# A change to a kernel

A Trainium2 kernel in raw Bass. Each change is traced through the code before it is run; then its result is given, and at the end why.

## The inputs

From the reference program:

~~~python
kernel_name = 'mk_decoder_preln_d4_seqx_r8_42da43'
~~~

The reference program's inputs, by name, type and shape:

~~~text
x: float32 [128, 64, 128]
ctx_1024: float32 [128, 64, 128]
mask_Bx1xSxS2_bf0: bool [128, 1, 64, 64]
L0_attn_Wq: float32 [128, 128]
L0_attn_Wk: float32 [128, 128]
L0_attn_Wv: float32 [128, 128]
L0_attn_Wo: float32 [128, 128]
L0_attn_bo: float32 [128]
L0_attn_Aq: float32 [16, 128]
L0_attn_Bq: float32 [128, 16]
L0_attn_Ak: float32 [16, 128]
L0_attn_Bk: float32 [128, 16]
L0_attn_Av: float32 [16, 128]
L0_attn_Bv: float32 [128, 16]
L0_attn_Ao: float32 [16, 128]
L0_attn_Bo: float32 [128, 16]
L0_xattn_w_q: float32 [128, 128]
L0_xattn_b_q: float32 [128]
L0_xattn_w_k: float32 [128, 128]
L0_xattn_b_k: float32 [128]
L0_xattn_w_v: float32 [128, 128]
L0_xattn_b_v: float32 [128]
L0_xattn_w_o: float32 [128, 128]
L0_xattn_b_o: float32 [128]
L0_ffn_gate_weight: float32 [64, 128]
L0_ffn_e_bias: float32 [64]
L0_ffn_w1: float32 [64, 64, 128]
L0_ffn_w2: float32 [64, 128, 64]
L0_ffn_w3: float32 [64, 64, 128]
L0_ffn_shared_gate: float32 [128, 128]
L0_ffn_shared_up: float32 [128, 128]
L0_ffn_shared_down: float32 [128, 128]
L1_attn_qkv_w: float32 [384, 128]
L1_attn_qkv_b: float32 [384]
L1_attn_proj_w: float32 [128, 128]
L1_attn_proj_b: float32 [128]
L1_attn_rel_pos_emb: float32 [255, 128]
L1_xattn_Wq: float32 [128, 128]
L1_xattn_bq: float32 [128]
L1_xattn_Wk: float32 [128, 128]
L1_xattn_bk: float32 [128]
L1_xattn_Wv: float32 [128, 128]
L1_xattn_bv: float32 [128]
L1_xattn_gamma: float32 [128]
L1_xattn_beta: float32 [128]
L1_ffn_w_gate: float32 [512, 128]
L1_ffn_w_up: float32 [512, 128]
L1_ffn_w_down: float32 [128, 512]
L2_attn_wq: float32 [128, 128]
L2_attn_wk: float32 [32, 128]
L2_attn_wv: float32 [32, 128]
L2_attn_wo: float32 [128, 128]
L2_xattn_wq: float32 [128, 128]
L2_xattn_wk: float32 [128, 128]
L2_xattn_wv: float32 [128, 128]
L2_xattn_wo: float32 [128, 128]
L2_xattn_bo: float32 [128]
L2_ffn_gate_w: float32 [16, 128]
L2_ffn_up_w: float32 [16, 512, 128]
L2_ffn_up_b: float32 [16, 512]
L2_ffn_gw: float32 [16, 512, 128]
L2_ffn_gb: float32 [16, 512]
L2_ffn_down_w: float32 [16, 128, 512]
L2_ffn_down_b: float32 [16, 128]
L2_ffn_sh_gate_w: float32 [256, 128]
L2_ffn_sh_up_w: float32 [256, 128]
L2_ffn_sh_down_w: float32 [128, 256]
L3_attn_Wq: float32 [128, 128]
L3_attn_bq: float32 [128]
L3_attn_Wk: float32 [8, 128]
L3_attn_Wv: float32 [8, 128]
L3_attn_bv: float32 [8]
L3_attn_Wo: float32 [128, 128]
L3_attn_bo: float32 [128]
L3_xattn_wq_w: float32 [128, 128]
L3_xattn_wq_b: float32 [128]
L3_xattn_wk_w: float32 [128, 128]
L3_xattn_wk_b: float32 [128]
L3_xattn_wv_w: float32 [128, 128]
L3_xattn_wv_b: float32 [128]
L3_xattn_wo_w: float32 [128, 128]
L3_xattn_wo_b: float32 [128]
L3_xattn_ln_g: float32 [128]
L3_xattn_ln_b: float32 [128]
L3_ffn_Wq: float32 [128, 128]
L3_ffn_Wk: float32 [128, 128]
L3_ffn_Wv: float32 [128, 128]
L3_ffn_Wo: float32 [128, 128]
L3_ffn_g1: float32 [128]
L3_ffn_b1: float32 [128]
L3_ffn_g2: float32 [128]
L3_ffn_b2: float32 [128]
L3_ffn_Wg: float32 [128, 8]
L3_ffn_W1: float32 [8, 128, 64]
L3_ffn_W2: float32 [8, 64, 128]
~~~

## The kernel

This version passes the check below. Parts that the changes do not touch are left out, as marked.

~~~python
from contextlib import ExitStack, contextmanager
import numpy as np
import concourse.bass as bass
from concourse import mybir
F32 = mybir.dt.float32
U8 = mybir.dt.uint8
U32 = mybir.dt.uint32
I32 = mybir.dt.int32
BF16 = mybir.dt.bfloat16
ALU = mybir.AluOpType
ACT = mybir.ActivationFunctionType
AX = mybir.AxisListType
P = 128
D = 128
S = 64
B = 128
T = B * S
TILES = T // P
QUADS = TILES // 4
QW = 4 * P
# ... lines 21 to 50 left out
def lasting_semaphores(k, new):
# ... lines 52 to 59 left out
    k.f_xn = new("f_xn")
    k.f_xT_psum = new("f_xT_psum")
    k.f_xT = new("f_xT")
# ... lines 63 to 85 left out
    k.b_xq_done = new("b_xq_done")
    k.b_xr_done = new("b_xr_done")
    k.b_pause_h = new("b_pause_h")
    k.b_pause_x = new("b_pause_x")
    k.f_neg = new("f_neg")
    k.f_nmr = new("f_nmr")
    k.b_scaled = new("b_scaled")
    k.b_down = new("b_down")
    k.b_hscaled = new("b_hscaled")
    k.b_res = new("b_res")
    k.b_gate = new("b_gate")
    k.b_xT = new("b_xT")
    k.b_hT = new("b_hT")
    k.bit_loaded = new("bit_loaded")
def dense_moe_semaphores(k, new):
    k.m_chain = new("m_chain")
    k.m_gate = new("m_gate")
    k.m_less = new("m_less")
    k.m_exp = new("m_exp")
    k.m_hidden = new("m_hidden")
    k.m_hT_psum = new("m_hT_psum")
    k.m_h_done = new("m_h_done")
    k.m_held = new("m_held")
    k.m_down = new("m_down")
    k.m_res = new("m_res")
    k.m_hT = new("m_hT")
def routed_semaphores(k, new):
    k.x_out_ready = [new("x_out0"), new("x_out1")]
    k.w_out_ready = [new("w_out0"), new("w_out1")]
    k.score_ready = new("score_ready")
    k.f_neg = new("f_neg")
    k.f_nmr = new("f_nmr")
    k.sig_ready = new("sig_ready")
    k.down_ready = new("down_ready")
    k.gated_ready = new("gated_ready")
    k.up_ready = new("up_ready")
    k.hidden_ready = new("hidden_ready")
    k.res_ready = new("res_ready")
    k.gate_ready = new("gate_ready")
    k.logit_ready = new("logit_ready")
    k.spill_ready = new("spill_ready")
    k.zero_ready = new("zero_ready")
    k.counts_out = new("counts_out")
    k.row64_ready = new("row64_ready")
    k.cum_ready = [new("cum0"), new("cum1")]
    k.step_done = new("step_done")
    k.cols_done = new("cols_done")
    k.shift_done = new("shift_done")
    k.ends_le = new("ends_le")
    k.row_psum = new("row_psum")
    k.row_cmp = new("row_cmp")
    k.row_tile = new("row_tile")
    k.row_sum = new("row_sum")
    k.tokenchain_ready = new("tokenchain_ready")
    k.reload_ready = new("reload_ready")
    k.pause_gather = new("pause_gather")
    k.pause_add = new("pause_add")
def small_experts_semaphores(k, new):
    k.r_chain = new("r_chain")
    k.r_group = new("r_group")
    k.r_selected = new("r_selected")
    k.r_w_raw = new("r_w_raw")
    k.r_cum = new("r_cum")
    k.r_cum_psum = new("r_cum_psum")
    k.e_y = new("e_y")
    k.e_index = new("e_index")
    k.e_xT_psum = new("e_xT_psum")
    k.e_col = new("e_col")
    k.e_scaled = new("e_scaled")
    k.e_added = new("e_added")
    k.e_sindex = new("e_sindex")
    k.e_sig = new("e_sig")
    k.e_gated = new("e_gated")
    k.e_h3 = new("e_h3")
    k.e_hid = new("e_hid")
    k.e_xT = new("e_xT")
    k.e_h1 = new("e_h1")
    k.e_w_ready = [new(f"e_w{b}") for b in range(4)]
    k.e_x_ready = [new(f"e_x{b}") for b in range(4)]
def large_experts_semaphores(k, new):
# ... lines 166 to 171 stand in the diff
    k.c_psum = new("c_psum")
    k.c_chain2 = new("c_chain2")
    k.c_total = new("c_total")
    k.g_biased = new("g_biased")
    k.g_index = new("g_index")
    k.g_xT_psum = new("g_xT_psum")
    k.g_col = new("g_col")
    k.g_scaled = new("g_scaled")
    k.g_added = [new("g_added0"), new("g_added1")]
    k.g_sindex = new("g_sindex")
    k.g_y = new("g_y")
    k.g_silu = new("g_silu")
    k.g_up = new("g_up")
    k.g_hid = new("g_hid")
    k.g_xT = new("g_xT")
    k.g_gate = new("g_gate")
    k.g_w_ready = [new("g_w0"), new("g_w1")]
    k.g_x_ready = [new("g_x0"), new("g_x1")]
class Kernel:
    pass
@contextmanager
def phase(k, *makers):
    handles = []
    k.phases += 1
    def new(name):
        handles.append(k.nc.alloc_semaphore(name=f"{name}_phase{k.phases}"))
        return handles[-1]
    for semaphores in makers:
        semaphores(k, new)
    yield
    k.nc.clear_and_free_semaphores(handles)
    k.nc.all_engine_barrier()
def tile_pipeline(eng, step, depth, count=TILES, unroll=2):
    lead = -(-depth // unroll) * unroll
    rounds = count // unroll
    for it in range(lead):
        step(it, it % unroll, count)
    with eng.Fori(lead // unroll, rounds) as group:
        for u in range(unroll):
            step(unroll * group + u, u, None)
    for it in range(unroll * rounds, count + depth - 1):
        step(it, it % unroll, count)
def ends_free(it, par):
    return it - par + 2
def active(it, back, ends):
    return ends is None or 0 <= it - back < ends
def positive(value):
    return not isinstance(value, int) or value > 0
NB = 3
CHAINS = [["L0_attn", "L0_xattn"], ["L1_attn", "L1_xattn"], ["L2_attn", "L2_xattn"], ["L3_attn", "L3_xattn", "L3_ffn"]]
def signals(name):
    names = ["mv_part", "mean_done", "mv_done", "var_done", "rstd_done", "nmr_done", "xn_done", "kT_done", "xT_done",
             "kblock_done", "first_rows", "s2_psum", "exp_done", "v_done", "o_psum", "on_done"]
    if name in CROSS:
        names += ["ctx_loaded", "loads_passed"]
    if name != "L1_xattn":
        names += ["oT_done", "y_read"]
    if name != "L3_xattn":
        names += ["low_rows", "s1_psum", "mT_done", "max_raw", "max_rest", "max_done", "inv_done"]
    if name in OUT_BIAS or name in POST_NORM:
        names += ["bias_done"]
    if name in POST_NORM:
        names += ["held_done", "post_mv_part", "post_mean_done", "post_mv_done", "post_var_done", "post_rstd_done",
                  "post_nmr_done", "post_scaled", "post_gained", "post_done"]
    if name == "L1_xattn":
        names += ["guard_pause", "v_raw", "v_high_done", "v_low_done", "guard_done", "max_guarded", "sum_done", "z_stored", "z_loaded",
                  "post_sum"]
    if name == "L3_xattn":
        names += ["mask_done"]
    if name == "L3_ffn":
        names += ["pre_mv_part", "pre_mv_done", "pre_var_done", "pre_rstd_done", "pre_held"]
    return names
PRENORM = 2
def depth_of(name):
    return {"L1_xattn": 12, "L3_xattn": 10}.get(name, 8)
def mix_back(name):
    return 6 if name == "L1_xattn" else 5
def post_back(name):
    return {"L1_xattn": 9, "L3_xattn": 7}[name]
def upto(it, back, ends, count=TILES):
# ... lines 252 to 320 left out
        for it in range(at, self.total + (depth or depth_of(self.names[-1])) - 1):
            step(it, it % NB)
def after(eng, c, signal, it, back, each=1):
# ... lines 324 to 331 left out
def moment(name, signal, it, back, later=0):
# ... lines 333 to 372 left out
        tile_pipeline(sp, step, depth_of(name), unroll=NB)
# ... lines 374 to 376 left out
def attention_pool(k, pool, c):
    nc = k.nc
    def step(it, par):
# ... lines 380 to 446 left out
        if norm is not None:
            name, xt = norm.name, stream_of(k, norm.name)[:, norm.columns()]
            after(pool, c, "held_done" if name == "L1_xattn" else "xn_done", it, 1)
            if name in POST_NORM:
                kept = k.held[:, norm.columns()]
# ... lines 452 to 459 left out
def stream_of(k, name):
    return k.held if name == "L3_ffn" else k.x
# ... lines 462 to 474 left out
def attention_pe(k, pe, c):
# ... lines 476 to 479 left out
    def add_rows(part, bank, keys, bk):
        if part.name == "L1_attn":
            pick, table = k.ident, (k.relposT if keys else k.relpos)[:, 512 * bk:512 * bk + 512]
# ... lines 483 to 522 left out
    def mix(part, buf, hh):
        for u in range(2):
            h = 8 * u + hh
            at = head_pos(h // GH, h % GH)
            for b in range(2):
                r = 1 - b if part.softmax and u else b
                rows = slice(S * r, S * r + S)
                mm = nc.tensor.matmul(k.ps_o[S * b:S * b + S, u, S * hh:S * hh + S],
                                      k.probT[rows, buf, at:at + S],
# ... lines 532 to 534 left out
    def step(it, par):
# ... lines 536 to 543 left out
        mm = None
# ... lines 545 to 557 left out
        if turn is not None:
            after(pe, c, "on_done", it, 6)
            mm = nc.tensor.transpose(k.ps_oT, k.o[:, b6, :], k.ident)
        if mm is not None:
            mm.then_inc(c.yv_psum, 1)
        mm = None
# ... lines 564 to 585 left out
        if norm is not None:
            after(pe, c, "xn_done", it, 1)
            mm = nc.tensor.transpose(k.ps_xT, k.xn[:, b1, :], k.ident)
# ... lines 589 to 634 left out
def attention_act(k, act, c):
    nc = k.nc
    def step(it, par):
# ... lines 638 to 642 left out
        if turn is not None:
# ... lines 644 to 647 left out
            nc.scalar.activation(k.oT[:, b6, :], k.ps_oT, ACT.Copy).then_inc(turn.did["oT_done"], 1)
        if value is not None and value.name not in VALUE_BIAS:
# ... lines 650 to 652 left out
            nc.scalar.activation(values(k, b3), heads_of(k.ps_v), ACT.Copy).then_inc(value.did["v_done"], 1)
        if norm is not None or project is not None or soft is not None:
            act.wait_ge(c.front_psum, c.fronts(it))
        if soft is not None:
            nc.scalar.activation(k.mT[:, b4, :], k.ps_mT, ACT.Copy).then_inc(soft.did["mT_done"], 1)
        if norm is not None:
# ... lines 659 to 663 left out
            else:
                if not norm.cross:
                    nc.scalar.activation(k.xnT[:, b1, P:P + S], k.ps_xT[:, 0:S], ACT.Copy)
                nc.scalar.activation(k.xnT[:, b1, 0:P], k.ps_xT, ACT.Copy).then_inc(norm.did["xT_done"], 1)
        if project is not None:
# ... lines 669 to 671 left out
            else:
                nc.scalar.activation(k.qT[:, b2, :], k.ps_q, ACT.Copy)
# ... lines 674 to 676 left out
            else:
                nc.scalar.activation(k.kT[:, b2, :], k.ps_k, ACT.Copy).then_inc(project.did["kT_done"], 1)
        if start is not None:
# ... lines 680 to 684 left out
            if start.name == "L1_xattn":
                nc.scalar.activation(k.held[:, start.columns()], k.x[:, start.columns()], ACT.Identity,
                                     scale=k.rstd[:, par, 0:1], bias=k.nmr[:, par, 0:1]).then_inc(start.did["held_done"], 1)
        if plain is not None:
            after(act, c, "o_psum", it, 5)
            nc.scalar.activation(k.o[:, b5, :].rearrange("p (u h d) -> p u h d", u=2, d=HD),
                                 mixed(k)[:, :, :, 0:HD], ACT.Copy).then_inc(plain.did["on_done"], 1)
# ... lines 692 to 697 left out
        if soft is not None:
            after(act, c, "s2_psum", it, 4)
            nc.scalar.activation(k.probT[:, b4, :], k.s2.rearrange("p c n -> p (c n)"), ACT.Exp).then_inc(
                soft.did["guard_done" if soft.name == "L1_xattn" else "exp_done"], 1)
    c.run(act, step)
def attention_dve(k, dve, c):
    nc = k.nc
    def post_sums(part, back, it, par):
        name, buf = part.name, (par - back) % NB
        post, kept = k.post[:, buf, :], k.held[:, part.columns()]
# ... lines 708 to 723 left out
    def joint_sums(start, part, back, it, par):
# ... lines 725 to 728 left out
        nc.vector.tensor_tensor(post, k.z[:, par, :], k.held[:, part.columns()], ALU.add).then_inc(part.did["post_sum"], 1)
# ... lines 730 to 753 left out
    def step(it, par):
# ... lines 755 to 762 left out
        if early is not None:
            buf = (par + PRENORM - 1) % NB
            after(dve, c, "pre_rstd_done", it, 1 - PRENORM)
            nc.vector.tensor_scalar(k.held[:, early.columns()], k.x[:, early.columns()], k.pre[:, buf, 0:1],
# ... lines 767 to 781 left out
        if value is not None and value.name in VALUE_BIAS:
# ... lines 783 to 815 left out
        if guard is not None:
            after(dve, c, "guard_done", it, 5)
            nc.vector.tensor_scalar(k.probT[:, b5, :], k.probT[:, b5, :], 0.0, None,
# ... lines 819 to 850 left out
        if plain is not None:
# ... lines 852 to 857 left out
            nc.vector.tensor_tensor(k.probT[:, b4, :].rearrange("p (h s) -> p h s", h=HEADS),
# ... lines 859 to 889 left out
        self.before, self.length, self.passed = tile * length, length, 0
# ... lines 891 to 897 left out
def bitlinear_weights(k, ps):
    nc = k.nc
    with nc.Block() as block:
# ... lines 901 to 904 left out
        def _(dve):
# ... lines 906 to 911 left out
            nc.vector.tensor_copy(k.ident_bf[:, :], k.ident).then_inc(k.bw_sum, 1)
# ... lines 913 to 948 left out
def quad_moments(k, dve, m, stream, it, par):
    nc, g = k.nc, m * TILES + 4 * it
    if positive(it - 1):
        dve.wait_ge(k.f_xn, g - 4)
# ... lines 953 to 958 left out
def bitlinear_pass(k, ps, m):
# ... lines 960 to 968 left out
    with nc.Block() as block:
# ... lines 970 to 993 left out
        def _(dve):
            def step(it, par, ends):
# ... lines 996 to 1004 left out
                if active(it, 1, ends):
# ... lines 1006 to 1008 left out
                    dve.wait_ge(k.f_xn, m * TILES + 4 * t + 4)
# ... lines 1010 to 1046 left out
        def _(pe):
# ... lines 1048 to 1063 left out
            def step(it, par, ends):
# ... lines 1065 to 1084 left out
                if active(it, 1, ends):
# ... lines 1086 to 1089 left out
                    for q in range(4):
                        mm = nc.tensor.transpose(ps[:, 4, 0:QW // 2].bitcast(BF16)[:, q * P:(q + 1) * P],
# ... lines 1092 to 1095 left out
        def _(act):
            def step(it, par, ends):
# ... lines 1098 to 1113 left out
                if active(it, 3, ends):
                    t = it - 3
                    for q in range(4):
# ... lines 1117 to 1119 left out
                        nc.scalar.activation(k.b_hqT[:, q, :], ps[:, [5, 7][q % 2], 0:INNER // 2].bitcast(BF16),
                                             ACT.Copy).then_inc(k.b_hT, 1)
                if active(it, 0, ends):
# ... lines 1123 to 1125 left out
                    nc.scalar.activation(k.pause_act[:, 0:1], k.eps[:, 0:1], ACT.Copy)
                    for q in range(4):
                        nc.scalar.activation(k.b_xn[:, par, q * P:(q + 1) * P], k.x[:, bass.ds((4 * it + q) * P, P)],
                                             ACT.Identity, scale=k.q_rstd[:, par, q:q + 1],
                                             bias=k.q_nmr[:, par, q:q + 1]).then_inc(k.f_xn, 1)
                if active(it, 1, ends):
# ... lines 1132 to 1135 left out
                    nc.scalar.activation(k.b_xqT[:, b, :], ps[:, 4, 0:QW // 2].bitcast(BF16), ACT.Copy).then_inc(k.b_xT, 1)
# ... lines 1137 to 1139 left out
def dense_moe_pass(k, ps, m):
    nc = k.nc
    GL = 15
    front = k.tf(m) * TILES
    def hT_bank(q):
        return ps[:, 4 + q % 2, :]
    with nc.Block() as block:
        @block.sync
        def _(sp):
            def step(it, par, ends):
                if active(it, 2, ends):
                    t = it - 2
                    sp.wait_ge(k.m_res, t + 1)
                    sp.dma_start(k.d["out"][bass.ds(t * QW, QW), :].rearrange("(q p) c -> p q c", p=P),
                                 k.x[:, bass.ds(t * QW, QW)].rearrange("p (q c) -> p q c", q=4)).then_inc(k.stored, 16)
# ... lines 1155 to 1163 left out
        def _(dve):
# ... lines 1165 to 1207 left out
            def step(it, par, ends):
                if active(it, 0, ends):
                    quad_stats(k, dve, m, k.held, it, par)
                if active(it, 0, ends):
                    if positive(front + 4 * it - 4):
                        dve.wait_ge(k.f_xT_psum, front + 4 * it - 4)
                    quad_norm(k, dve, m, k.held, it, par, k.q_xn[:, par, :])
# ... lines 1215 to 1226 left out
                if active(it, 2, ends):
                    t = it - 2
                    xt = k.x[:, bass.ds(t * QW, QW)]
                    nc.vector.tensor_tensor(xt, xt, k.held[:, bass.ds(t * QW, QW)], ALU.add).then_inc(k.m_held, 1)
# ... lines 1231 to 1235 left out
        def _(pe):
            def transposes(t, q):
# ... lines 1238 to 1240 left out
                for c in range(4):
                    mm = nc.tensor.transpose(hT_bank(q)[:, c * P:(c + 1) * P], k.m_h[q][:, c * P:(c + 1) * P], k.ident)
# ... lines 1243 to 1251 left out
            def step(it, par, ends):
                if active(it, 1, ends):
                    t, b = it - 1, 1 - par
                    pe.wait_ge(k.f_xT, front + 4 * t + 4)
                    for q in range(4):
                        mm = nc.tensor.matmul(ps[:, 7, ME * q:ME * (q + 1)], k.q_xnT[:, b, q * P:(q + 1) * P],
                                              k.moe_gate[:, :], start=True, stop=True)
                    mm.then_inc(k.m_gate, 1)
                    for q in range(4):
                        if positive(4 * t + q - 3):
                            pe.wait_ge(k.m_h_done, 4 * t + q - 3)
                        nc.tensor.matmul(ps[:, q, :], k.q_xnT[:, b, q * P:(q + 1) * P], k.moe_w1[:, :], start=True,
                                         stop=True).then_inc(k.m_hidden, 1)
                if active(it, 0, ends):
                    pe.wait_ge(k.f_xn, m * TILES + 4 * it + 4)
                    if positive(front + 4 * it):
                        pe.wait_ge(k.f_xT, front + 4 * it)
                    if positive(GL * (it - 1) + 1):
                        pe.wait_ge(k.m_chain, GL * (it - 1) + 1)
                    for q in range(4):
                        mm = nc.tensor.transpose(ps[:, 7, q * P:(q + 1) * P], k.q_xn[:, par, q * P:(q + 1) * P], k.ident)
                    mm.then_inc(k.f_xT_psum, 4)
# ... lines 1274 to 1282 left out
        def _(act):
            def step(it, par, ends):
# ... lines 1285 to 1288 left out
                if active(it, 0, ends):
                    act.wait_ge(k.f_xT_psum, front + 4 * it + 4)
                    if positive(4 * (it - 1)):
                        act.wait_ge(k.m_hidden, 4 * (it - 1))
                    nc.scalar.activation(k.q_xnT[:, par, :], ps[:, 7, :], ACT.Identity, scale=k.norm_cols[:, 2:3],
                                         bias=k.norm_cols[:, 3:4]).then_inc(k.f_xT, 4)
                if active(it, 2, ends):
                    t = it - 2
                    for q in range(4):
# ... lines 1298 to 1300 left out
                        nc.scalar.activation(k.m_hTs[q], hT_bank(q), ACT.Copy).then_inc(k.m_hT, 1)
            tile_pipeline(act, step, 3, count=QUADS)
class Routed:
    def __init__(self, name, experts, blocks, shared, scratch):
        self.name = name
        self.E = experts
# ... lines 1307 to 1311 left out
def quad_stats(k, dve, m, stream, it, par):
    nc, g = k.nc, m * TILES + 4 * it
    if positive(g - 4):
        dve.wait_ge(k.f_xn, g - 4)
# ... lines 1316 to 1324 left out
def quad_pool(k, pool, m, it, par):
    nc, g = k.nc, m * TILES + 4 * it
    pool.wait_ge(k.f_var, g + 4)
    if positive(g - 4):
        pool.wait_ge(k.f_xn, g - 4)
    nc.gpsimd.tensor_tensor(k.q_rstd[:, par, :], k.q_vareps[:, par, :], k.half_power[:, 0:1].broadcast_to([P, 4]),
                            ALU.pow).then_inc(k.f_rstd, 4)
def quad_norm(k, dve, m, stream, it, par, out):
    nc, g = k.nc, m * TILES + 4 * it
    dve.wait_ge(k.f_rstd, g + 4)
    for q in range(4):
        nc.vector.tensor_scalar(out[:, q * P:(q + 1) * P], stream[:, bass.ds((4 * it + q) * P, P)],
                                k.q_meanvar[:, par, q, 0:1], k.q_rstd[:, par, q:q + 1], ALU.subtract,
                                ALU.mult).then_inc(k.f_xn, 1)
def route_pass(k, ps, m, r):
    nc = k.nc
    E = r.E
    CL = 56
    GL = 1
    front = k.tf(m) * TILES
# ... lines 1345 to 1347 left out
    with nc.Block() as block:
        @block.gpsimd
        def _(pool):
# ... lines 1351 to 1366 left out
            def groups(t, b):
                pool.wait_ge(k.score_ready, t + 1)
                if positive(t - 1):
                    pool.wait_ge(k.r_chain, CL * (t - 1))
                nc.gpsimd.tensor_tensor(by_tile(k.r_sfc2[:, b, :]), by_tile(k.r_score[:, b, :]),
                                        k.e_bias[:, :].rearrange("p (o e) -> p o e", o=1).broadcast_to([P, 4, E]),
                                        ALU.add).then_inc(k.r_group, 1)
            def weigh(t, b):
                pool.wait_ge(k.r_selected, t + 1)
                if positive(8 * (t - b)):
                    pool.wait_ge(k.w_out_ready[b], 8 * (t - b))
                nc.gpsimd.tensor_tensor(k.r_w[:, b, :], k.r_score[:, b, :], k.r_sel[:, b, :],
# ... lines 1379 to 1388 left out
        def _(sp):
            def step(it, par, ends):
                if active(it, 1, ends):
                    t, b = it - 1, 1 - par
                    rows = r.table[bass.ds(4 * t * P, 4 * P), :].rearrange("(q p) c -> p q c", p=P)
                    sp.wait_ge(k.f_xn, m * TILES + 4 * t + 4)
                    sp.dma_start(rows[:, :, 0:D], k.q_xn[:, b, :].rearrange("p (q c) -> p q c", q=4)
                                 ).then_inc(k.x_out_ready[b], 16)
                if active(it, 2, ends):
# ... lines 1398 to 1400 left out
                    sp.dma_start(rows[:, :, D:D + E], k.r_w[:, b, 0:4 * E].rearrange("p (q e) -> p q e", q=4)
                                 ).then_inc(k.w_out_ready[b], 16)
                if active(it, 3, ends):
                    sp.wait_ge(k.res_ready, it - 2)
                    sp.dma_start(k.x_dram[bass.ds((it - 3) * QW, QW), :].rearrange("(q p) c -> p q c", p=P),
                                 k.x[:, bass.ds((it - 3) * QW, QW)].rearrange("p (q c) -> p q c", q=4)
# ... lines 1407 to 1409 left out
            for b in range(2):
                sp.wait_ge(k.x_out_ready[b], 8 * QUADS)
                sp.wait_ge(k.w_out_ready[b], 8 * QUADS)
        @block.vector
        def _(dve):
            nc.vector.memset(k.r_carry[:, :], 0.0).then_inc(k.r_cum, 1)
            def stats(it, par):
                g = m * TILES + 4 * it
                if positive(it - 1):
                    dve.wait_ge(k.f_xn, g - 4)
# ... lines 1420 to 1430 left out
            def residual(t):
                dve.wait_ge(k.down_ready, t + 1)
                xt = k.x[:, bass.ds(t * QW, QW)]
                nc.vector.tensor_tensor(xt, xt, ps[:, 6, :], ALU.add).then_inc(k.res_ready, 1)
            def route(t, b):
# ... lines 1436 to 1473 left out
                for q in range(4):
                    nc.vector.max(k.r_top[:, 8 * q:8 * q + 8], sfc[:, E * q:E * (q + 1)]).then_inc(k.r_chain, 1)
# ... lines 1476 to 1478 left out
                for q in range(4):
                    nc.vector.match_replace(left[:, E * q:E * (q + 1)], k.r_top[:, 8 * q:8 * q + 8],
                                            sfc[:, E * q:E * (q + 1)], LOWEST).then_inc(k.r_chain, 1)
# ... lines 1482 to 1494 left out
                nc.vector.scalar_tensor_tensor(by_tile(w), by_tile(w), ROUTE_SCALE,
                                               k.r_sum[:, 4:8].rearrange("p (q o) -> p q o", o=1).broadcast_to([P, 4, E]),
# ... lines 1497 to 1507 left out
        def _(pe):
            def step(it, par, ends):
                if active(it, 1, ends):
                    t, b = it - 1, 1 - par
                    xT = k.q_xnT[:, b, :]
                    pe.wait_ge(k.f_xT, front + 4 * t + 4)
                    if positive(t):
                        pe.wait_ge(k.score_ready, t)
                    for q in range(4):
                        mm = nc.tensor.matmul(ps[:, 4, E * q:E * (q + 1)], xT[:, q * P:(q + 1) * P], k.router[r.name][:, :],
                                              start=True, stop=True)
                    mm.then_inc(k.logit_ready, 1)
                if active(it, 3, ends):
                    t, b = it - 3, 1 - par
                    pe.wait_ge(k.r_selected, t + 1)
                    pe.wait_ge(k.r_cum, 2 * t + 1)
                    for q in range(4):
                        mm = nc.tensor.matmul(ps[0:E, 5, q * P:QW], k.r_sel[:, b, E * q:E * (q + 1)],
                                              k.consts[:, C_UPPER:C_UPPER + QW - q * P], start=q == 0, stop=q == 3,
                                              skip_group_check=True)
                    mm.then_inc(k.r_cum_psum, 1)
                if active(it, 0, ends):
                    pe.wait_ge(k.f_xn, m * TILES + 4 * it + 4)
                    if positive(front + 4 * it):
                        pe.wait_ge(k.f_xT, front + 4 * it)
                    for q in range(4):
                        mm = nc.tensor.transpose(ps[:, 7, q * P:(q + 1) * P], k.q_xn[:, par, q * P:(q + 1) * P], k.ident)
                    mm.then_inc(k.f_xT_psum, 4)
                if active(it, 2, ends):
                    t, b = it - 2, par
                    pe.wait_ge(k.hidden_ready, t + 1)
                    if positive(t):
                        pe.wait_ge(k.res_ready, t)
                    for q in range(4):
                        mm = nc.tensor.matmul(ps[:, 6, q * P:(q + 1) * P], hidden[:, b, q * P:(q + 1) * P],
                                              k.sh_down[r.name][:, 0, :], start=True, stop=True)
                    mm.then_inc(k.down_ready, 1)
                if active(it, 1, ends):
                    t = it - 1
                    if positive(t):
                        pe.wait_ge(k.sig_ready, t)
                    nc.tensor.matmul(ps[:, 0, :], k.sh_gate[r.name][:, 0:P], xT, start=True, stop=True).then_inc(k.gate_ready, 1)
                    if positive(t):
                        pe.wait_ge(k.hidden_ready, t)
                    nc.tensor.matmul(ps[:, 2, :], k.sh_up[r.name][:, 0:P], xT, start=True, stop=True).then_inc(k.up_ready, 1)
            tile_pipeline(pe, step, 4, count=QUADS)
        @block.scalar
        def _(act):
            def step(it, par, ends):
                if active(it, 0, ends):
                    act.wait_ge(k.f_nmr, it + 1)
                    if positive(8 * (it - par)):
                        act.wait_ge(k.x_out_ready[par], 8 * (it - par))
                    if positive(front + 4 * it - 4):
                        act.wait_ge(k.f_xT_psum, front + 4 * it - 4)
                    nc.scalar.activation(k.pause_act[:, 0:1], k.eps[:, 0:1], ACT.Copy)
                    for q in range(4):
                        nc.scalar.activation(k.q_xn[:, par, q * P:(q + 1) * P], k.x[:, bass.ds((4 * it + q) * P, P)],
                                             ACT.Identity, scale=k.q_rstd[:, par, q:q + 1],
                                             bias=k.q_nmr[:, par, q:q + 1]).then_inc(k.f_xn, 1)
                if active(it, 1, ends):
                    t, b = it - 1, 1 - par
                    act.wait_ge(k.logit_ready, t + 1)
                    if positive(t - 1):
                        act.wait_ge(k.r_w_raw, t - 1)
                    nc.scalar.activation(k.r_score[:, b, 0:4 * E], ps[:, 4, 0:4 * E], ACT.Sigmoid).then_inc(k.score_ready, 1)
                if active(it, 3, ends):
                    t = it - 3
                    act.wait_ge(k.r_cum_psum, t + 1)
                    act.wait_ge(k.r_cum, 2 * t + 1)
                    nc.scalar.activation(k.held[0:E, bass.ds(t * QW, QW)], ps[0:E, 5, :], ACT.Identity,
                                         bias=k.r_carry[0:E, 0:1]).then_inc(k.r_cum, 1)
                    act.wait_ge(k.r_cum, 2 * t + 2)
                    nc.scalar.activation(k.r_carry[0:E, 0:1], ps[0:E, 5, QW - 1:QW], ACT.Identity,
                                         bias=k.r_carry[0:E, 0:1]).then_inc(k.r_cum, 1)
                if active(it, 0, ends):
                    act.wait_ge(k.f_xT_psum, front + 4 * it + 4)
                    if positive(it - 1):
                        act.wait_ge(k.up_ready, it - 1)
                    nc.scalar.activation(k.q_xnT[:, par, :], ps[:, 7, :], ACT.Copy).then_inc(k.f_xT, 4)
                if active(it, 1, ends):
                    t, b = it - 1, 1 - par
                    act.wait_ge(k.gate_ready, t + 1)
                    if positive(t - 1):
                        act.wait_ge(k.down_ready, t - 1)
                    nc.scalar.activation(hidden[:, b, :], ps[:, 0, :], ACT.Silu).then_inc(k.sig_ready, 1)
            tile_pipeline(act, step, 4, count=QUADS)
def score_pass(k, ps, m, r):
    nc = k.nc
    E = r.E
    front = k.tf(m) * TILES
    scoreT = k.prob[0:E, :, QW:2 * QW]
    with nc.Block() as block:
        @block.gpsimd
        def _(pool):
            def step(it, par, ends):
                if active(it, 0, ends):
                    quad_scale(k, pool, m, it, par)
            tile_pipeline(pool, step, 3, count=QUADS)
        @block.sync
        def _(sp):
            def step(it, par, ends):
                if active(it, 1, ends):
                    t, b = it - 1, 1 - par
                    rows = r.table[bass.ds(4 * t * P, 4 * P), :].rearrange("(q p) c -> p q c", p=P)
# ... lines 1613 to 1623 stand in the diff
            tile_pipeline(sp, step, 3, count=QUADS)
            for b in range(2):
                sp.wait_ge(k.x_out_ready[b], 8 * QUADS)
                sp.wait_ge(k.w_out_ready[b], 8 * QUADS)
                sp.wait_ge(k.s_out_ready[b], 8 * QUADS)
# ... lines 1629 to 1681 stand in the diff
                        act.wait_ge(k.x_out_ready[par], 8 * (it - par))
                    if positive(it - 1):
                        act.wait_ge(k.f_xT_psum, front + 4 * it - 4)
                    nc.scalar.activation(k.pause_act[:, 0:1], k.eps[:, 0:1], ACT.Copy)
                    for q in range(4):
# ... lines 1687 to 1695 stand in the diff
    W = T // 8
    FC = r.FC
    CC = 7
    cap = float(r.NB * P)
    score, work, work2, cum = k.prob[:, 0, :], k.prob[:, 1, :], k.probT[:, 0, :], k.probT[:, 1, :]
    chunk, earlier = k.consts[:, C_CHUNK:C_CHUNK + P], k.consts[:, C_EARLIER:C_EARLIER + P]
    hidden = [h[:, 0:FC * QW].rearrange("p (c n) -> p c n", c=FC) for h in (k.relpos, k.relposT)]
    with nc.Block() as block:
        @block.sync
        def _(sp):
            sp.dma_start(score, k.score_dram.rearrange("e (c n) -> (e c) n", c=8)).then_inc(k.c_io, 16)
            def step(it, par, ends):
                if active(it, 2, ends):
                    t = it - 2
                    sp.wait_ge(k.res_ready, t + 1)
                    sp.dma_start(k.x_dram[bass.ds(t * QW, QW), :].rearrange("(q p) c -> p q c", p=P),
                                 k.x[:, bass.ds(t * QW, QW)].rearrange("p (q c) -> p q c", q=4)
                                 ).then_inc(k.spill_ready, 16)
            tile_pipeline(sp, step, 3, count=QUADS)
            sp.wait_ge(k.c_io, 16)
            sp.wait_ge(k.spill_ready, 16 * QUADS)
        @block.gpsimd
        def _(pool):
            nc.gpsimd.memset(k.c_thr[:, 0, :], 0.0).then_inc(k.c_zero, 1)
        @block.vector
        def _(dve):
            dve.wait_ge(k.c_zero, 1)
            dve.wait_ge(k.c_io, 16)
            thr, cand, reached, best = k.c_thr[:, 0, :], k.c_cand[:, :], k.c_reached[:, :], k.c_best[:, :]
            def step(it, par, ends):
                if active(it, 0, ends):
                    count = Count(it, CC)
                    nc.vector.tensor_tensor(cand.bitcast(I32), thr.bitcast(I32).broadcast_to([P, 3]),
                                            k.bits[:, bass.ds(3 * it, 3)], ALU.bitwise_or).then_inc(k.c_chain, 1)
                    dve.wait_ge(k.c_chain, count.next())
                    for j in range(3):
                        nc.vector.tensor_scalar(k.c_work[:, j, :], score, cand[:, j:j + 1], None, ALU.is_ge, ALU.add,
                                                accum_out=k.c_count[:, j:j + 1]).then_inc(k.c_chain, 1)
                        counted = count.next()
                    dve.wait_ge(k.c_chain, counted)
                if active(it, 1, ends):
                    t, b = it - 1, 1 - par
                    dve.wait_ge(k.sig_ready, t + 1)
                    dve.wait_ge(k.up_ready, t + 1)
                    nc.vector.tensor_tensor(hidden[b], hidden[b], ps[:, 3:3 + FC, :], ALU.mult).then_inc(k.hidden_ready, 1)
                if active(it, 2, ends):
                    t = it - 2
                    dve.wait_ge(k.down_ready, t + 1)
                    xt = k.x[:, bass.ds(t * QW, QW)]
                    nc.vector.tensor_tensor(xt, xt, ps[:, 5, :], ALU.add).then_inc(k.res_ready, 1)
                if active(it, 0, ends):
                    dve.wait_ge(k.c_psum, it + 1)
                    nc.vector.scalar_tensor_tensor(reached, ps[:, 0, 0:3], cap, cand, ALU.is_ge,
                                                   ALU.mult).then_inc(k.c_chain, 1)
                    dve.wait_ge(k.c_chain, count.next())
                    nc.vector.tensor_reduce(best, reached, AX.X, ALU.max).then_inc(k.c_chain, 1)
                    dve.wait_ge(k.c_chain, count.next())
                    nc.vector.tensor_tensor(thr, thr, best, ALU.max).then_inc(k.c_chain, 1)
                    dve.wait_ge(k.c_chain, count.next())
                    assert count.passed == CC
            tile_pipeline(dve, step, 3, count=QUADS)
            count = Count(0, 99)
            nc.vector.tensor_scalar(work, score, thr, None, ALU.is_gt, ALU.add, accum_out=k.c_count[:, 3:4]).then_inc(k.c_chain2, 1)
            dve.wait_ge(k.c_chain2, count.next())
            nc.vector.tensor_scalar(work2, score, thr, None, ALU.is_equal, ALU.add, accum_out=k.c_count[:, 4:5]).then_inc(k.c_chain2, 1)
            dve.wait_ge(k.c_chain2, count.next())
            nc.vector.tensor_tensor_scan(cum, work2, work2, 0.0, ALU.add, ALU.max).then_inc(k.c_chain2, 1)
            dve.wait_ge(k.c_chain2, count.next())
            dve.wait_ge(k.c_psum, QUADS + 2)
            nc.vector.tensor_scalar(k.c_count[:, 5:6], ps[:, 0, 4:5], -cap, None, ALU.add).then_inc(k.c_chain2, 1)
            dve.wait_ge(k.c_chain2, count.next())
            nc.vector.tensor_tensor(k.c_count[:, 6:7], k.c_count[:, 5:6], ps[:, 0, 5:6], ALU.add).then_inc(k.c_chain2, 1)
            dve.wait_ge(k.c_chain2, count.next())
            nc.vector.tensor_scalar(cum, cum, k.c_count[:, 6:7], 0.0, ALU.add, ALU.is_le).then_inc(k.c_chain2, 1)
            dve.wait_ge(k.c_chain2, count.next())
            nc.vector.tensor_tensor(work2, work2, cum, ALU.mult).then_inc(k.c_chain2, 1)
            dve.wait_ge(k.c_chain2, count.next())
            nc.vector.tensor_tensor(work, work, work2, ALU.add).then_inc(k.c_chain2, 1)
            dve.wait_ge(k.c_chain2, count.next())
            nc.vector.tensor_tensor_scan(cum, work, work, 0.0, ALU.add, ALU.max).then_inc(k.c_chain2, 1)
# ... lines 1776 to 1781 left out
        def _(pe):
            def step(it, par, ends):
                if active(it, 0, ends):
                    pe.wait_ge(k.c_chain, CC * it + 4)
                    nc.tensor.matmul(ps[:, 0, 0:3], chunk, k.c_count[:, 0:3], start=True, stop=True).then_inc(k.c_psum, 1)
                    xT = k.held[:, bass.ds(it * QW, QW)]
# ... lines 1788 to 1824 left out
def find_slots(k, ps, r):
    nc = k.nc
    E, NB = r.E, r.NB
    ROWS = TILES + 1
    CW = E * P
    half = min(E, 32)
    halves = [(e, e + half) for e in range(0, E, half)]
    if NB == 1:
        counts = k.held[0:E, :]
        here, ahead = k.x[:, 0:CW], k.held[:, 0:CW]
        wide = k.held[:, 0:2 * half * P].bitcast(BF16)
        steps = [k.probT[:, 0:2, :].rearrange("p b n -> p (b n)").bitcast(BF16), wide[:, 0:half * P]]
        after = [k.prob[:, :, :].rearrange("p b n -> p (b n)").bitcast(BF16), wide[:, half * P:2 * half * P]]
        after = [a[:, 0:half * P] for a in after]
        steps = [a[:, 0:half * P] for a in steps]
    else:
        counts = k.probT[:, 1, :]
        here, ahead = k.x[:, 0:CW], k.x[:, CW:2 * CW]
        steps = [k.prob[:, 0, :].bitcast(BF16)[:, 0:CW]]
        after = [k.held[:, :].bitcast(BF16)[:, 0:CW * NB]]
    parts = E if NB == 1 else P
    by_head = [a.rearrange("p (e t) -> p e t", t=P) for a in (here, ahead)]
    steps = [a.rearrange("p (e t) -> p e t", t=P) for a in steps]
    after = [a.rearrange("p (e b t) -> p e b t", b=NB, t=P) for a in after]
# ... lines 1849 to 1851 left out
    with nc.Block() as block:
        @block.sync
        def _(sp):
            rows = k.cum_dram[0:E * TILES, :].rearrange("(p n) t -> p (n t)", p=parts)
# ... lines 1856 to 1862 left out
            tiles = k.cum_dram[0:E * TILES, :].rearrange("(e n) t -> n e t", n=TILES)
# ... lines 1864 to 1900 left out
        def _(act):
            for g in range(len(groups)):
# ... lines 1903 to 1906 left out
                nc.scalar.activation(k.row_le[:, g % 2, :, P - 1:P], bank[:, :, P - 1:P], ACT.Copy).then_inc(k.row_tile, 1)
        @block.vector
        def _(dve):
# ... lines 1910 to 1933 left out
            for i, (first, last) in enumerate(halves):
# ... lines 1935 to 1938 left out
                if NB > 1:
                    for b in range(NB):
                        nc.vector.tensor_scalar(k.slot_ends[0:ROWS, 0:E, b:b + 1], by_head[0][0:ROWS, 0:E, P - 1:P],
# ... lines 1942 to 1957 left out
def small_experts(k, ps, r):
    nc = k.nc
    E, F = r.E, 64
# ... lines 1961 to 1973 left out
    with nc.Block() as block:
        @block.sync
        def _(sp):
# ... lines 1977 to 1983 left out
            tile_pipeline(sp, step, 5, count=E, unroll=4)
        @block.gpsimd
        def _(pool):
# ... lines 1987 to 2008 left out
            tile_pipeline(pool, step, 5, count=E, unroll=4)
            pool.wait_ge(k.e_added, 16 * E)
        @block.vector
        def _(dve):
# ... lines 2013 to 2041 left out
            tile_pipeline(dve, step, 5, count=E, unroll=4)
        @block.tensor
        def _(pe):
            def step(it, u, ends):
                par = u % 2
                if active(it, 3, ends):
# ... lines 2048 to 2051 left out
                    nc.tensor.transpose(ps[:, 4, 0:P], xe[:, v, 0:D], k.ident).then_inc(k.e_xT_psum, 1)
# ... lines 2053 to 2066 left out
            tile_pipeline(pe, step, 5, count=E, unroll=4)
        @block.scalar
        def _(act):
            def step(it, u, ends):
                par = u % 2
                if active(it, 3, ends):
# ... lines 2073 to 2076 left out
                    nc.scalar.activation(xeT[:, b, :], ps[:, 4, 0:P], ACT.Copy).then_inc(k.e_xT, 1)
# ... lines 2078 to 2080 left out
                    nc.scalar.activation(sig[:, b, :], ps[0:F, 0, 0:P], ACT.Sigmoid).then_inc(k.e_sig, 1)
            tile_pipeline(act, step, 5, count=E, unroll=4)
def large_experts(k, ps, r):
# ... lines 2084 to 2087 left out
    steps = r.E * r.NB * P // H
    w = k.held[:, 0:2 * WC].rearrange("p (b n) -> p b n", b=2)
    hid = k.held[:, 2 * WC:2 * WC + 2 * NC * H].rearrange("p (b c n) -> p b c n", b=2, c=NC)
# ... lines 2091 to 2099 left out
    with nc.Block() as block:
# ... lines 2101 to 2183 left out
        def _(pe):
            def step(it, u, ends):
                par = u % 2
                if active(it, 2, ends):
# ... lines 2188 to 2192 left out
                    for q in range(4):
                        mm = nc.tensor.transpose(ps[:, 4, q * P:(q + 1) * P], xg[:, b, q, 0:D], k.ident)
# ... lines 2195 to 2219 left out
        def _(act):
            def step(it, u, ends):
                par = u % 2
                if active(it, 2, ends):
# ... lines 2224 to 2228 left out
                    nc.scalar.activation(xgT[:, b, :], ps[:, 4, :], ACT.Copy).then_inc(k.g_xT, 1)
# ... lines 2230 to 2249 left out
def background_loads(k, sp, d, routed, stages):
# ... lines 2251 to 2258 left out
    for name in routed:
        loads += [(k.sh_gate[name][:, :], d[f"sh_gate_{name}"]), (k.sh_up[name][:, :], d[f"sh_up_{name}"]),
                  (k.sh_down[name][:, :, :], d[f"sh_down_{name}"]), (k.router[name][:, :], d[f"router_{name}"])]
# ... lines 2262 to 2267 left out
def build(nc, d, stages):
    k = Kernel()
    k.nc, k.d, k.phases, k.x_loads = nc, d, 0, 0
    with ExitStack() as ctx:
# ... lines 2272 to 2276 left out
        k.held = sb("held", [P, TILES * D])
# ... lines 2278 to 2303 left out
        k.prob = sb("prob", [P, 2, HEADS * S])
        k.probT = sb("probT", [P, NB, HEADS * S])
# ... lines 2306 to 2327 left out
        k.bit_raw = k.held[:, 0:3 * INNER].rearrange("p (w n) -> p w n", w=3)
# ... lines 2329 to 2341 left out
        k.b_h = k.held[:, 0:8 * INNER].rearrange("p (b q n) -> p b q n", b=2, q=4)
        k.magic = sb("magic", [P, 1])
        k.wide = k.probT[:, 0:2, :]
        k.halves = k.kblock[:, 0:2, :, :].rearrange("p b c n -> p b (c n)")
        k.b_xn = k.probT[:, 0:2, 0:QW]
        k.b_xq = k.probT[:, 0:2, QW:QW + QW // 2].bitcast(BF16)
        k.b_xqT = k.probT[:, 0:2, QW + QW // 2:2 * QW].bitcast(BF16)
        k.b_hq = k.held[:, 8 * INNER:12 * INNER].bitcast(BF16).rearrange("p (b q n) -> p b q n", b=2, q=4)
# ... lines 2350 to 2359 left out
        k.m_h = [k.relpos[:, 0:QW], k.relpos[:, QW:2 * QW], kb[:, 0, :], kb[:, 1, :]]
        k.m_hTs = [k.probT[:, b, h * QW:(h + 1) * QW] for b in range(2) for h in range(2)]
# ... lines 2362 to 2365 left out
        k.router = {"L0_ffn": sb("router0", [P, 64]), "L2_ffn": sb("router2", [P, 16])}
        k.bits = sb("bits", [P, 3 * QUADS], I32)
        k.r_score = sb("r_score", [P, 2, 256])
# ... lines 2369 to 2391 left out
        k.q_xn = k.prob[:, :, 0:QW]
        k.q_xnT = k.prob[:, :, QW:2 * QW]
# ... lines 2394 to 2398 left out
        k.row_le = k.probT[:, 2, :].rearrange("p (b u t) -> p b u t", b=2, u=4)
# ... lines 2400 to 2415 left out
        k.score_dram = dram("score_dram", (16, T))
# ... lines 2417 to 2423 left out
        ps = ctx.enter_context(nc.psum_tensor("ps", [P, 8, 512], F32))
        k.ident = k.consts[:, C_ID:C_ID + P]
# ... lines 2426 to 2439 left out
        with nc.Block() as block:
# ... lines 2441 to 2465 left out
            def _(pe):
# ... lines 2467 to 2471 left out
                for a in range(4):
                    nc.tensor.transpose(ps[0:HEADS, 1, a * P:(a + 1) * P], k.rel_table[:, a, :],
                                        k.ident).then_inc(k.rel_psum, 1)
            @block.scalar
            def _(act):
                act.wait_ge(k.rel_psum, 4)
                nc.scalar.activation(k.rel_tableT[:, :], ps[0:HEADS, 1, 0:4 * P], ACT.Copy).then_inc(k.rel_T, 1)
            @block.vector
            def _(dve):
# ... lines 2481 to 2494 left out
                nc.vector.tensor_copy(k.ident_bf[:, :], k.ident).then_inc(k.lora_done, 1)
# ... lines 2496 to 2550 left out
def constants():
# ... lines 2552 to 2569 left out
    c[:, C_UPPER + P:C_UPPER + QW] = 1.0
# ... lines 2571 to 2651 left out
~~~

## The check

Each version is built for the chip and then run in the instruction-level simulator with its race detector on. The run must end, and the outputs must be finite and agree with the reference within bounds. A version can fail by a data race, a semaphore race, a deadlock, NaN or inf, wrong values, a read of memory that it has not written, or a refusal by the build. The simulator fills memory that was never written with NaN and refuses most reads of bytes that still belong to an earlier tile. The race detector takes semaphore waits and drains, with what follows from them, as order. Queue order serves between TensorE's matmuls and transposes, except in the row-tile case below; on another engine it does not order a compute instruction's write after an earlier compute instruction's read, whatever the distance. It also counts as data races, when nothing orders them, two engines on one PSUM bank and 32-partition quadrant, reads included; two matmuls from different row tiles of one tiling mode into one bank and quadrant; and two Pool instructions in which different Q7 cores both read or both write the same 16 partitions, the cores being counted from each operand's start partition. A wait on an engine's compute instruction covers its earlier compute instructions. Most reads of SBUF or PSUM bytes last written under another tensor's name are refused, padding included.

## Change 1, to the kernel above

~~~diff
--- before.py
+++ after.py
@@ -166,6 +166,7 @@
     k.s_out_ready = [new("s_out0"), new("s_out1")]
     k.r_scoreT = new("r_scoreT")
     k.r_logitT = new("r_logitT")
+    k.xT_held = new("xT_held")
     k.c_io = new("c_io")
     k.c_zero = new("c_zero")
     k.c_chain = new("c_chain")
@@ -1613,11 +1614,11 @@
                     sp.wait_ge(k.f_xn, m * TILES + 4 * t + 4)
                     sp.dma_start(rows[:, :, 0:D], k.q_xn[:, b, :].rearrange("p (q c) -> p q c", q=4)
                                  ).then_inc(k.x_out_ready[b], 16)
-                    sp.wait_ge(k.r_scoreT, t + 1)
-                    sp.dma_start(k.score_dram[:, bass.ds(t * QW, QW)], scoreT[:, b, :]).then_inc(k.s_out_ready[b], 16)
                 if active(it, 2, ends):
                     t, b = it - 2, par
                     rows = r.table[bass.ds(4 * t * P, 4 * P), :].rearrange("(q p) c -> p q c", p=P)
+                    sp.wait_ge(k.r_scoreT, t + 1)
+                    sp.dma_start(k.score_dram[:, bass.ds(t * QW, QW)], scoreT[:, b, :]).then_inc(k.s_out_ready[b], 16)
                     sp.wait_ge(k.score_ready, t + 1)
                     sp.dma_start(rows[:, :, D:D + E], k.r_score[:, b, 0:4 * E].rearrange("p (q e) -> p q e", q=4)
                                  ).then_inc(k.w_out_ready[b], 16)
@@ -1629,53 +1630,48 @@
         @block.vector
         def _(dve):
             def step(it, par, ends):
-                if active(it, 2, ends):
-                    t, b = it - 2, par
-                    dve.wait_ge(k.logit_ready, t + 1)
-                    if positive(8 * (t - b)):
-                        dve.wait_ge(k.w_out_ready[b], 8 * (t - b))
-                    nc.vector.tensor_copy(k.r_score[:, b, 0:4 * E], ps[:, b, 0:4 * E]).then_inc(k.score_ready, 1)
                 if active(it, 0, ends):
                     quad_moments(k, dve, m, k.x, it, par)
+                if active(it, 1, ends):
+                    t, b = it - 1, 1 - par
+                    dve.wait_ge(k.f_xT, front + 4 * t + 4)
+                    nc.vector.tensor_copy(k.held[:, bass.ds(t * QW, QW)], k.q_xnT[:, b, :]).then_inc(k.xT_held, 1)
             tile_pipeline(dve, step, 3, count=QUADS)
         @block.tensor
         def _(pe):
             def step(it, par, ends):
+                if active(it, 1, ends):
+                    t, b = it - 1, 1 - par
+                    pe.wait_ge(k.f_xn, m * TILES + 4 * t + 4)
+                    if positive(t - 1):
+                        pe.wait_ge(k.f_xT, front + 4 * t - 4)
+                    for q in range(4):
+                        mm = nc.tensor.transpose(ps[:, 6 + b, q * P:(q + 1) * P], k.q_xn[:, b, q * P:(q + 1) * P], k.ident)
+                    mm.then_inc(k.f_xT_psum, 4)
                 if active(it, 2, ends):
                     t, b = it - 2, par
-                    pe.wait_ge(k.r_scoreT, t + 1)
-                    if positive(t - 1):
-                        pe.wait_ge(k.score_ready, t - 1)
-                    for q in range(4):
-                        mm = nc.tensor.matmul(ps[:, b, E * q:E * (q + 1)], scoreT[:, b, q * P:(q + 1) * P], k.ident[0:E, 0:E],
-                                              start=True, stop=True)
-                    mm.then_inc(k.logit_ready, 1)
-                if active(it, 1, ends):
-                    t, b = it - 1, 1 - par
                     pe.wait_ge(k.f_xT, front + 4 * t + 4)
                     if positive(t - 1):
                         pe.wait_ge(k.r_scoreT, t - 1)
-                    nc.tensor.matmul(ps[0:E, 2 + b, :], k.router[r.name][:, :], k.held[:, bass.ds(t * QW, QW)], start=True,
+                    nc.tensor.matmul(ps[0:E, 2 + b, :], k.router[r.name][:, :], k.q_xnT[:, b, :], start=True,
                                      stop=True).then_inc(k.r_logitT, 1)
-                if active(it, 0, ends):
-                    pe.wait_ge(k.f_xn, m * TILES + 4 * it + 4)
-                    if positive(it - 1):
-                        pe.wait_ge(k.f_xT, front + 4 * it - 4)
-                    for q in range(4):
-                        mm = nc.tensor.transpose(ps[:, 6 + par, q * P:(q + 1) * P], k.q_xn[:, par, q * P:(q + 1) * P], k.ident)
-                    mm.then_inc(k.f_xT_psum, 4)
+                    if positive(t - 1):
+                        pe.wait_ge(k.score_ready, t - 1)
+                    for q in range(4):
+                        mm = nc.tensor.matmul(ps[:, b, E * q:E * (q + 1)], k.q_xnT[:, b, q * P:(q + 1) * P],
+                                              k.router[r.name][:, :], start=True, stop=True)
+                    mm.then_inc(k.logit_ready, 1)
             tile_pipeline(pe, step, 3, count=QUADS)
         @block.scalar
         def _(act):
             def step(it, par, ends):
                 if active(it, 1, ends):
                     t, b = it - 1, 1 - par
-                    act.wait_ge(k.r_logitT, t + 1)
-                    if positive(8 * (t - b)):
-                        act.wait_ge(k.s_out_ready[b], 8 * (t - b))
+                    act.wait_ge(k.f_xT_psum, front + 4 * t + 4)
                     if positive(t - 1):
                         act.wait_ge(k.logit_ready, t - 1)
-                    nc.scalar.activation(scoreT[:, b, :], ps[0:E, 2 + b, :], ACT.Sigmoid).then_inc(k.r_scoreT, 1)
+                        act.wait_ge(k.xT_held, t - 1)
+                    nc.scalar.activation(k.q_xnT[:, b, :], ps[:, 6 + b, :], ACT.Copy).then_inc(k.f_xT, 4)
                 if active(it, 0, ends):
                     act.wait_ge(k.f_nmr, it + 1)
                     if positive(8 * (it - par)):
@@ -1687,9 +1683,16 @@
                         nc.scalar.activation(k.q_xn[:, par, q * P:(q + 1) * P], k.x[:, bass.ds((4 * it + q) * P, P)],
                                              ACT.Identity, scale=k.q_rstd[:, par, q:q + 1],
                                              bias=k.q_nmr[:, par, q:q + 1]).then_inc(k.f_xn, 1)
-                if active(it, 0, ends):
-                    act.wait_ge(k.f_xT_psum, front + 4 * it + 4)
-                    nc.scalar.activation(k.held[:, bass.ds(it * QW, QW)], ps[:, 6 + par, :], ACT.Copy).then_inc(k.f_xT, 4)
+                if active(it, 2, ends):
+                    t, b = it - 2, par
+                    act.wait_ge(k.r_logitT, t + 1)
+                    if positive(8 * (t - b)):
+                        act.wait_ge(k.s_out_ready[b], 8 * (t - b))
+                    nc.scalar.activation(scoreT[:, b, :], ps[0:E, 2 + b, :], ACT.Sigmoid).then_inc(k.r_scoreT, 1)
+                    act.wait_ge(k.logit_ready, t + 1)
+                    if positive(8 * (t - b)):
+                        act.wait_ge(k.w_out_ready[b], 8 * (t - b))
+                    nc.scalar.activation(k.r_score[:, b, 0:4 * E], ps[:, b, 0:4 * E], ACT.Sigmoid).then_inc(k.score_ready, 1)
             tile_pipeline(act, step, 3, count=QUADS)
 def choose_tokens(k, ps, r):
     nc = k.nc
~~~

### Trace

1. The diff, in order.
   - Semaphores: adds `xT_held`.
   - SP: the `scoreT` to `score_dram` DMA moves from `active(it, 1)` to `active(it, 2)`, on `s_out_ready[b]`.
   - DVE: drops the `r_score` copy from banks 0/1. Adds a copy of `k.q_xnT[:, b, :]` into `k.held`, which increments `xT_held`.
   - PE: transposes into banks 6/7 move to `active(it, 1)`. The router matmul into banks 2/3 moves to `active(it, 2)` and reads `q_xnT`. The transposes of `scoreT` into banks 0/1 become four matmuls of `q_xnT` with the router.
   - ACT: the bank 6/7 evacuation now writes `q_xnT[b]` at `active(it, 1)`. Both sigmoids, to `scoreT` and to `r_score`, stand at `active(it, 2)`.

2. Could the rescheduling deadlock? Take it=0: ACT needs `f_nmr >= 1`, which comes from the DVE moments and Pool, then writes `q_xn[0]`.
   - At it=1, PE waits `f_xn` for tile 0, transposes into bank 6, and ACT writes `q_xnT[0]`. DVE copies it after `f_xT >= front + 4`.
   - At it=2, PE transposes tile 1, then runs both tile 0 products. ACT evacuates tile 1, normalises tile 2, then takes `r_logitT >= 1` and `logit_ready >= 1`.
   - At it=3, tile t=2, ACT waits `logit_ready >= 1` and `xT_held >= 1`, both supplied by trip 2 or earlier.
   - At a middle trip, it=8, ACT's t=7 needs `logit_ready >= 6`, made by PE at trip 7. Its t=6 needs `s_out_ready[0] >= 48`, three DMAs for tiles 0, 2 and 4, which SP issued by trip 6.
   - On the last trip, it=17 (QUADS is 16), only t=15 is active, with b=1. Its wait is 8*(15-1)=112, which is seven DMAs, tiles 1 to 13. No cycle appears.

3. Are the transposed `q_xn` slots safe? ACT rewrites `q_xn[par]` for tile `it` after `f_xT_psum >= front + 4*it - 4`, which covers tiles 0 to it-2. It also waits on `x_out_ready[par]` for the DMA reading that slot. At it=2 that is one transposed tile and 16 from the DMA of tile 0. Both readers of slot 0 are closed.

4. PSUM banks 6/7: PE writes bank 6+b for tile t after `f_xT >= front + 4*t - 4`, so tile t-2 was evacuated. At t=2 this asks front+4, tile 0. Banks 2/3 are guarded by `r_scoreT >= t - 1`, banks 0/1 by `score_ready >= t - 1`; at t=2 both ask for one, tile 0. Every PSUM reader is now ACT, so each bank is handed back before its next write. For the router product, `r_logitT >= t + 1` precedes the read, and `logit_ready >= t + 1` precedes the other. The four matmuls each use `start=True` on disjoint columns and none accumulates, so clearing the bank's bits loses no data.

5. Operand shapes: K=128 rows on both sides. `router["L2_ffn"]` is `[P, 16]` and `score_dram` has 16 rows, which fits E=16. The output `ps[:, b, E*q:E*(q+1)]` is 128 by 16 and lies in one bank. The sigmoids write fp32 SBUF from PSUM. DVE copies fp32 SBUF to SBUF. These are legal operands.

6. Who owns the bytes of `q_xnT` in this pass? The build has `k.q_xnT = k.prob[:, :, QW:2 * QW]`. The pass has `scoreT = k.prob[0:E, :, QW:2 * QW]`, untouched by the diff. So `scoreT[:, b, :]` is exactly partitions 0 to 15 of `q_xnT[:, b, :]`. In the version before, the normalised transpose went straight to `held`, so `scoreT` had those bytes to itself. Now both live there.

7. Does anything order ACT's `scoreT` write after PE's last read of `q_xnT`? Tile 0, it=2: PE issues the router matmul, `then_inc(k.r_logitT, 1)`, then four matmuls that read `k.q_xnT[:, b, q * P:(q + 1) * P]` over all 128 partitions, ending in `logit_ready`.
   - ACT executes `act.wait_ge(k.r_logitT, t + 1)`, which is 1, then writes `scoreT[:, 0, :]`. `act.wait_ge(k.logit_ready, t + 1)` stands after that write.
   - The `s_out_ready` wait is skipped at t=0, and later counts only DMAs of older tiles.
   - ACT's earlier waits in the trip reach tile 1's transposes, which PE issues before the tile 0 products. Hence the four reads and the ACT write on partitions 0 to 15, slot 0, are unordered. The Trainium skill says the engines are independent processors, synchronised only through semaphores. This is a data race on every tile.

8. The DVE copy of the same slot: DVE reads `q_xnT[:, 0, :]` into `held` for tile 0 after `f_xT`. Before the `scoreT` write of tile 0, ACT has waited for no `xT_held` count at all (the wait needs t >= 2). At trip it=8, ACT's t=7 waits `xT_held >= 6`, which covers tiles 0 to 5, then writes `scoreT` for tile 6. Tile 6's copy is uncovered, and no PE wait depends on `xT_held`. Could the Pool and DVE statistics chain supply the order? In the steady trip, DVE performs `quad_moments` for `it` before the copy of it-1, so ACT's `f_nmr >= it + 1` reaches DVE only up to the copy of tile it-2. For it=8 that would be tile 6, so the statistics chain may close this one in mid-run, if the unprinted Pool lines wait as their names suggest.

9. Step 8's chain ends where `active(it, 0)` ends. At it=16 and it=17 no `f_nmr` wait occurs. For tile 15 at it=17, ACT's latest `xT_held` wait was at it=16 with t=15, value 14, tiles 0 to 13. Tile 15's copy, issued at trip 16, is therefore unordered with the `scoreT` write even on the generous reading.

10. The DMA side: SP reads `scoreT[:, 0, :]` for tile 0 at trip 2. ACT's next write of `q_xnT[:, 0, :]`, tile 2 at it=3, waits for `f_xT_psum`, `logit_ready >= 1` and `xT_held >= 1`. The `s_out_ready[0]` wait comes only at it=4, before the `scoreT` write. The DMA of tile 0 is thus unordered against a write over its source, a third race.

11. Weighing: waits progress and PSUM is handed over correctly, so a hang is not expected. Actual overwrites could also corrupt logits, but the race is present from tile 0 on any schedule. The race detector is expected to report ACT's `scoreT` write against the PE or DVE reads of the aliased `prob` bytes first.

Verdict before the run: it fails with a data race (chance of passing: 3 in 100).

### Result

The version failed with a data race.

~~~text
RaceCondition: Single-core race (core 0)
WRITE(prob) without proper synchronization with prior op READ(prob) which is PE instruction #48819, but this WRITE is only synchronized with PE instructions through #48818.
Prior Instruction I-22820 :  PE Matmult out=[dt.float32@ps_set:[[4096, 128], [1, 16]]] in=[dt.float32@router2_set:[[16, 128], [1, 16]], dt.float32@prob_set+512:[[2048, 128], [1, 128]]] start_tensor_calc=True stop_tensor_calc=True tile_size=(128, 128) tile_position=(0, 0) 
Current Instruction I-22946 : ACT Activation wait:S[r_logitT_phase6]>=1 out=[dt.float32@prob_set+512:[[2048, 16], [1, 512]]] in=[dt.float32@ps_set+1024:[[4096, 16], [1, 512]], 0, 1, 0] func=ActivationFunctionType.Sigmoid  update:S[r_scoreT_phase6]++1
~~~

## Trying a fix

Steps 6 and 7 found this fault. `I-22946`, the sigmoid behind `r_logitT_phase6`>=1, writes `prob_set+512` on 16 partitions; `I-22820`, PE #48819 and the first of the four products, reads it, while the wait reaches only #48818. `scoreT` needs bytes of its own, which also closes steps 8 to 10.

~~~diff
--- before.py
+++ after.py
@@ -1598,5 +1598,5 @@
     E = r.E
     front = k.tf(m) * TILES
-    scoreT = k.prob[0:E, :, QW:2 * QW]
+    scoreT = k.probT[0:E, 0:2, 0:QW]
     with nc.Block() as block:
         @block.gpsimd
~~~

With `scoreT` in `probT`, `q_xnT` is written only by the evacuation, whose `logit_ready` and `xT_held` waits cover its readers two tiles back; `s_out_ready[b]` guards `scoreT`. The shape is unchanged and no space is added. `choose_tokens` overwrites both slots of `probT` anyway, and `bitlinear_pass` fills them beside what are likely the same statistics helpers. The risk is an unprinted user or alias of `probT` in this pass, which seems small. Chance of passing: 90 in 100.

The patched version passed the check.

The run confirms that separate bytes for `scoreT` end the reported race, and that nothing else fails the check; the patched version was not run on a chip. The patch cures the fault, adds no wait and keeps the whole change. It takes only the first `QW` columns of slots 0 and 1 of `probT`, on partitions 0 to 15, during this pass. That no left-out line uses them there was a guess, which the pass supports.

## Why change 1 failed

The deciding rule comes from the check's text: a write is ordered after another engine's earlier read only by semaphore waits or drains, with what follows from them, that reach that read. Before change 1 the transpose went into `k.held`, so `scoreT` shared its columns of `prob` with no live data.

A chip is exposed too: the Trainium skill's overview calls unsynchronised access by independent engines a real hazard, and here sigmoids could replace `q_xnT` before PE reads it.

The trace in hindsight. The forecast was right. Step 7 decided it, on step 6's overlap.

One side remark in step 8 is wrong: "no PE wait depends on `xT_held`". ACT waits `xT_held >= t - 1` before the evacuation that increments `f_xT`, and PE waits on `f_xT`, so the dependence exists indirectly. It reaches only tiles 0 to t-2, so it does not cover tile 6's copy.

Step 8's mid-run closure leans on left-out lines of Pool and of `quad_moments`. The failing run does not settle the further races of steps 8 to 10, since the check stopped at tile 0. The patched version has none of them, because `scoreT` no longer shares bytes with `q_xnT`.

To carry over. When a change redirects an intermediate into another named view, resolve every view of that tensor to partitions and columns, and for each overlapping writer check that its waits cover every earlier reader, on each engine and in each DMA, not just the first.
